# A change to a kernel

A Trainium2 kernel in raw Bass. Each change is traced through the code before it is run; then its result is given, and at the end why.

## The inputs

From the reference program:

~~~python
kernel_name = 'mk_conv_preact_d2_conv_nchw64_r2_781dd5'
~~~

The reference program's inputs, by name, type and shape:

~~~text
x: float32 [8, 32, 128, 128]
L0_conv_w_x_r: float32 [32, 32, 16]
L0_conv_w_x_i: float32 [32, 32, 16]
L0_conv_w_y_r: float32 [32, 32, 16]
L0_conv_w_y_i: float32 [32, 32, 16]
L0_conv_mix_w: float32 [32, 32]
L0_conv_mix_b: float32 [32]
L1_conv_w_om: float32 [27, 32, 3, 3]
L1_conv_b_om: float32 [27]
L1_conv_weight: float32 [32, 32, 3, 3]
L1_conv_bias: float32 [32]
~~~

## The kernel

This version passes the check below. Parts that the changes do not touch are left out, as marked.

~~~python
import itertools
import concourse.bass as bass
from concourse import mybir
from contextlib import ExitStack
fp32 = mybir.dt.float32
fp16 = mybir.dt.float16
i32 = mybir.dt.int32
u32 = mybir.dt.uint32
ALU = mybir.AluOpType
ACT = mybir.ActivationFunctionType
AX = mybir.AxisListType
C = 32
H = W = 128
IPG = 4
P = IPG * C
HW = H * W
MODES = 16
KS = 3
TAPS = KS * KS
REACH = 2
NSH = 2 * REACH + 1
REG_R, REG_C = 8, 16
TILE_R, TILE_C = 2, 8
TOP, LEFT = 3, 4
PADR = TOP + H + TOP
PADC = LEFT + W + LEFT
NT = W // TILE_C
NPAIR = H // TILE_R
PX = TILE_R * W
OMC = 3 * TAPS
OMG = IPG * C
SQ = NSH * NSH
BLK = 32
QUADS = P // BLK
ROUNDS = KS * TILE_R
RB = IPG * KS
RPX = RB * BLK
RW = QUADS * RPX
SLOT = IPG * NT
YXM = 3 * ROUNDS // TILE_R * RB
VGROUPS = [(0, 1, 2), (3, 4, 5), (6, 7, 8), (9, 10, 11), (12, 13), (14, 15)]
TAPC = TAPS * TILE_R * TILE_C
OM_AT, OMT_AT, CONV_AT = 0, 1, 4
T_AT = (1, 2, 3, 5)
HATS_AT = 2
V_ACT = (1, 1, 1, 0, 1, 1)
UNROLL = 2
NV2 = IPG * KS
BN_EPS = 1e-5
XCH = 512
NXC = HW // XCH
RPC = XCH // W
LOADS = 8
XHR = 8
def v_count(act, gi):
    return sum(1 for a in V_ACT[:gi] if a == act)
VN = [v_count(0, len(VGROUPS)), v_count(1, len(VGROUPS))]
def build(nc, g_count, x, wxr, wxi, wyr, wyi, mixt, mixb, womt, bom, wct, biasc,
          dft, inv, ident_d, perm, sel, cols, gtab, out):
    ctx = ExitStack()
    with ctx:
        def sb(name, shape, dt=fp32):
            return ctx.enter_context(nc.sbuf_tensor(name, shape, dt))
        def pb(name, shape, dt=fp32):
            return ctx.enter_context(nc.psum_tensor(name, shape, dt))
        def sem(name):
            return ctx.enter_context(nc.semaphore(name))
        x1_d = nc.dram_tensor("x1_scratch", (g_count * P, HW), fp32, kind="Internal").ap()
        xh_d = nc.dram_tensor("xh_scratch", (g_count * P, PADR * PADC), fp32, kind="Internal").ap()
        xt_d = nc.dram_tensor("xt_scratch", (g_count * IPG * HW, C), fp32, kind="Internal").ap()
        AW = ROUNDS * RW
        VW = NT * TAPC
        UW = TILE_R * 2 * TAPS * IPG * NSH
        OMW = IPG * TILE_R * PADC
# ... lines 75 to 77 left out
        X = [big[:, g * HW:(g + 1) * HW] for g in range(g_count)]
        A, VS, XT = areas[0:2], areas[2:4], areas[4:6]
        PT = areas[6].rearrange("p (s n) -> p s n", s=2)
        PH = areas[6].bitcast(fp16).rearrange("p (s n h) -> p s n h", s=2, h=2)
        U = areas[7].rearrange("p (i m k) -> p i m k", i=TILE_R, k=NSH)
        HT = areas[8].rearrange("p (s i m k) -> p s i m k", s=2, i=TILE_R, k=NSH)
        wino = areas[9].rearrange("p (s b r x) -> p s b r x", s=2, b=IPG, r=TILE_R)
        ident = sb("ident", [P, P])
        dft_s = sb("dft_s", [H, 2 * MODES])
        inv_s = sb("inv_s", [2 * MODES, H])
        wsp = sb("wsp", [C, 4, C * MODES])
        mwb = sb("mwb", [P, P])
        mixb_s = sb("mixb_s", [P, 1])
        wom = sb("wom", [KS * C, KS, C])
        bom_s = sb("bom_s", [OMG, 1])
        wc = sb("wc", [KS * C, KS, C])
        v2 = sb("v2", [KS * C, IPG, KS, PX])
        bias_s = sb("bias_s", [P, 1])
        perm_s = sb("perm_s", [P, P])
        sel_s = sb("sel_s", [P, (TILE_R + KS - 1) * (KS + 1), P], fp16)
        cols_s = sb("cols_s", [P, 4 + NSH])
        stats = sb("stats", [P, NXC, 6])
        mv = sb("mv", [P, 2, 2])
# ... lines 101 to 107 left out
        xx = sb("xx", [P, 2, 2, H])
        wm = sb("wm", [P, 2, P])
        strips = sb("strips", [P, PADC // TILE_C, REG_R, TILE_C])
        zero = sb("zero", [P, TOP * PADC])
        win = sb("win", [P, 2, REG_R, PADC])
        stg = win
        x1r = sb("x1r", [P, 2, PX])
        outs = sb("outs", [P, 2, PX])
        om_s = sb("om_s", [P, PX])
        msk = sb("msk", [P, TILE_R, TAPS * IPG])
        reach = sb("reach", [P, TILE_R, 2 * TAPS * IPG])
        prod = sb("prod", [P, 2, RB, SQ])
        halves = sb("halves", [P, 2, RPX])
        half = halves[:, :, :].rearrange("p s n -> p (s n)").bitcast(fp16) \
# ... lines 122 to 125 left out
        at = [0]
        def take(rows, n, dt=fp32):
            t = big[0:rows, at[0]:at[0] + n]
            at[0] += n
            return t if dt == fp32 else t.bitcast(dt)
# ... lines 131 to 151 left out
        g_val = take(P, 4 * TAPS * C)
        g_tmp = take(P, TAPS * C)
        g_acc = take(P, TAPS * C)
        g_vT = take(KS * C, KS * W)
        g_out = take(C, W)
        pE = pb("pE", [P, QUADS * 512])
        pD = [pE[:, i * 512:(i + 1) * 512] for i in range(2)]
        pH = [pE[:, i * 512:(i + 1) * 512] for i in range(2, 4)]
        pV = [pb(f"pV{i}", [P, 512]) for i in range(2)]
        pM = pb("pM", [P, 512])
        pR = pb("pR", [P, 512])
        ident_ld = sem("ident_ld")
        const_ld = sem("const_ld")
        zeroed = sem("zeroed")
        blocks_ld = sem("blocks_ld")
# ... lines 167 to 187 left out
        norm1 = sem("norm1")
        xh_done = sem("xh_done")
        xh_st = [sem(f"xh_st{i}") for i in range(2)]
        pad_st = sem("pad_st")
        win_ld = [sem(f"win_ld{i}") for i in range(2)]
        wino_ld = [sem(f"wino_ld{i}") for i in range(2)]
        v2_ld = sem("v2_ld")
        x1_ld = [sem(f"x1_ld{i}") for i in range(2)]
        out_st = [sem(f"out_st{i}") for i in range(2)]
        om_done = sem("om_done")
        om_act = sem("om_act")
        omT_done = sem("omT_done")
        sub_done = sem("sub_done")
        reach_done = sem("reach_done")
        msk_done = sem("msk_done")
# ... lines 203 to 210 left out
        e_act = sem("e_act")
        e_dve = sem("e_dve")
        strips_done = sem("strips_done")
        t_done = sem("t_done")
        xt_done = sem("xt_done")
        v_done = sem("v_done")
        v_act = sem("v_act")
        v_dve = sem("v_dve")
        conv_done = sem("conv_done")
        out_ready = sem("out_ready")
        reach_col = sem("reach_col")
        reach_row = sem("reach_row")
        flag_set = sem("flag_set")
        g_const = sem("g_const")
        g_row_ld = sem("g_row_ld")
        g_row_T = sem("g_row_T")
# ... lines 227 to 229 left out
        images = g_count * IPG
        kinds = ("load", "om", "act", "idx", "valT", "copy", "conv", "out", "store", "own")
        g_sem = [{k: sem(f"g_{k}{g}") for k in kinds} for g in range(g_count)]
        g_gather = [[sem(f"g_gather{i}_{m}") for m in range(4)] for i in range(images)]
        OWN = 31
        NCONST = 9
        NBLOCK = 4 * IPG + 2 * KS
        N_XH = H // XHR
        PAIRS = g_count * NPAIR
        LOADROWS = H // LOADS
        LOADCH = NXC // LOADS
        def wait(eng, s, v):
            if not (isinstance(v, int) and v <= 0):
                eng.wait_ge(s, v)
        def steps(eng, step):
            def peeled(first, end):
                for N in range(first, end):
                    step(N, N % 2, [0 <= N - k < PAIRS for k in range(4)], lambda n: divmod(n, NPAIR))
            peeled(0, 4)
            for g in range(g_count):
                first, loops = g * NPAIR + 4, (NPAIR - 5) // UNROLL
                with eng.Fori(0, loops) as j:
                    for q in range(UNROLL):
                        step(j * UNROLL + (first + q), q % 2, [True] * 4,
                             lambda n, g=g: (g, n - g * NPAIR))
                peeled(first + loops * UNROLL, (g + 1) * NPAIR + (4 if g + 1 < g_count else 3))
        def evacuate(q, gi):
            tiles = VGROUPS[gi]
            n = len(tiles)
            dst = VS[q].rearrange("p (k t n) -> p t k n", k=KS, t=NT)[:, tiles[0]:tiles[0] + n]
            return dst, pV[gi % 2][:, 0:n * TAPC].rearrange("p (t k n) -> p t k n", t=n, k=KS)
        def expanded(q, r, h):
            src = pE[:, h * 1024:(h + 1) * 1024].rearrange("p (a n) -> p a n", a=2)[:, :, 0:RPX]
            return A[q][:, r * RW + h * (RW // 2):r * RW + (h + 1) * (RW // 2)] \
                .rearrange("p (a n j) -> p a n j", a=2, j=2), src.rearrange("p a (j n) -> p a n j", j=2)
        def rounds(on, N, q, r, ahead):
            if r + ahead < ROUNDS:
                return (N - 1, 1 - q, r + ahead) if on[1] else None
            return (N, q, r + ahead - ROUNDS) if on[0] else None
        block = ctx.enter_context(nc.Block())
        @block.sync
        def _(sp):
            def load_images(g):
                xg = x[g * IPG:(g + 1) * IPG].rearrange("b c h w -> (b c) (h w)")
                for i in range(LOADS):
                    lo, hi = i * LOADROWS * W, (i + 1) * LOADROWS * W
                    sp.dma_start(X[g][:, lo:hi], xg[:, lo:hi]).then_inc(x_ld[g][i], 16)
            sp.dma_start(ident[:, :], ident_d).then_inc(ident_ld, 16)
            load_images(0)
            for dst, src in ((dft_s[:, :], dft), (inv_s[:, :], inv),
# ... lines 280 to 284 left out
                             (perm_s[:, :], perm), (sel_s[:, :, :], sel)):
                sp.dma_start(dst, src).then_inc(const_ld, 16)
            for g in range(1, g_count):
                load_images(g)
            sp.wait_ge(zeroed, 1)
            for b in range(IPG):
                r, m = slice(b * C, (b + 1) * C), slice(b * C, b * C + OMC)
                sp.dma_start(mwb[r, r], mixt).then_inc(blocks_ld, 16)
                sp.dma_start(mixb_s[r, :], mixb).then_inc(blocks_ld, 16)
                sp.dma_start(bom_s[m, :], bom).then_inc(blocks_ld, 16)
                sp.dma_start(bias_s[r, :], biasc).then_inc(blocks_ld, 16)
            for ky in range(KS):
                r, k = slice(ky * C, (ky + 1) * C), slice(ky * KS, (ky + 1) * KS)
                sp.dma_start(wom[r, :, 0:OMC], womt[k].rearrange("k c m -> c k m")).then_inc(blocks_ld, 16)
                sp.dma_start(wc[r, :, :], wct[k].rearrange("k c o -> c k o")).then_inc(blocks_ld, 16)
            for g in range(g_count):
                for edge in (0, TOP + H):
                    sp.dma_start(xh_d[g * P:(g + 1) * P, edge * PADC:(edge + TOP) * PADC],
                                 zero[:, :]).then_inc(pad_st, 16)
            for g in range(g_count):
                for i in range(LOADS):
                    lo, hi = i * LOADROWS * W, (i + 1) * LOADROWS * W
                    sp.wait_ge(x1_done, g * NXC + (i + 1) * LOADCH)
                    sp.dma_start(x1_d[g * P:(g + 1) * P, lo:hi], X[g][:, lo:hi]).then_inc(x1_st, 16)
                with sp.Fori(0, N_XH // 2) as j:
                    for q in range(2):
# ... lines 311 to 316 left out
            for q in range(2):
                sp.wait_ge(xh_st[q], 16 * (N_XH // 2) * g_count)
            def load_window(n, q, place):
                g, local = place(n)
                wait(sp, strips_done, n - 1)
                src = local * (TILE_R * PADC)
                sp.dma_start(win[:, q, :, :].rearrange("p a b -> p (a b)"),
                             xh_d[g * P:(g + 1) * P, bass.ds(src, REG_R * PADC)]).then_inc(win_ld[q], 16)
                wait(sp, om_done, n - 1)
                for ky in range(KS):
                    rows = xh_d[g * P:(g + 1) * P, bass.ds(src + (TOP - 1 + ky) * PADC, TILE_R * PADC)]
                    sp.dma_start(wino[ky * C:(ky + 1) * C, q, :, :, :].rearrange("c b r x -> c b (r x)"),
                                 rows.rearrange("(b c) n -> c b n", b=IPG)).then_inc(wino_ld[q], 16)
            def step(N, q, on, place):
                if isinstance(N, int) and N == 0:
                    load_window(0, 0, place)
                if not isinstance(N, int) or N + 1 < PAIRS:
                    load_window(N + 1, 1 - q, place)
                if on[3]:
                    g, local = place(N - 3)
                    sp.wait_ge(out_ready, N - 2)
                    sp.dma_start(out[g * P:(g + 1) * P, bass.ds(local * PX, PX)], outs[:, 1 - q, :]) \
                        .then_inc(out_st[1 - q], 16)
                if on[1]:
                    g, local = place(N - 1)
                    wait(sp, out_ready, N - 2)
                    sp.dma_start(x1r[:, 1 - q, :], x1_d[g * P:(g + 1) * P, bass.ds(local * PX, PX)]) \
                        .then_inc(x1_ld[1 - q], 16)
                if on[2]:
                    sp.wait_ge(v_act, (N - 1) * VN[1])
                    sp.wait_ge(v_dve, (N - 1) * VN[0])
                    wait(sp, conv_done, N - 2)
                    for b in range(IPG):
                        for ky in range(KS):
                            sp.dma_start(v2[ky * C:(ky + 1) * C, b, :, :].rearrange("c k n -> c (k n)"),
                                         VS[q][b * C:(b + 1) * C, ky * KS * PX:(ky + 1) * KS * PX]) \
                                .then_inc(v2_ld, 16)
            steps(sp, step)
            for q in range(2):
                sp.wait_ge(out_st[q], 16 * (NPAIR // 2) * g_count)
            sp.wait_ge(flag_set, 1)
            far = sp.value_load(flag_i[0:1, 0:1], min_val=0, max_val=1)
            with sp.If(far > 0):
                sp.dma_start(g_tab, gtab).then_inc(g_const, 16)
                sp.dma_start(g_bom, bom.rearrange("m o -> o m").to_broadcast([P, OMC])).then_inc(g_const, 16)
                sp.dma_start(g_wom, womt.rearrange("k c m -> c k m")).then_inc(g_const, 16)
                sp.dma_start(g_wc, wct.rearrange("(j k) c o -> (k c) j o", j=KS)).then_inc(g_const, 16)
                for g in range(g_count):
                    xt_v = xt_d[g * IPG * HW:(g + 1) * IPG * HW, :].rearrange("(i y x) c -> x y i c", i=IPG, y=H)
# ... lines 366 to 375 left out
                for i in range(images):
                    m = g_sem[i // IPG]
                    at0 = (i % IPG) * H
                    with sp.Fori(0, H) as y:
                        sp.dma_start(g_win.rearrange("p r x -> p (r x)"),
                                     xh_d[i * C:(i + 1) * C, bass.ds(y * PADC + (TOP - 1) * PADC, KS * PADC)]) \
                            .then_inc(m["load"], 16)
                        sp.dma_start(g_x1, x1_d[i * C:(i + 1) * C, bass.ds(y * W, W)]).then_inc(m["load"], 16)
                        sp.wait_ge(m["out"], y + (at0 + 1))
                        sp.nop(nofuse=True)
                        sp.dma_start(out[i * C:(i + 1) * C, bass.ds(y * W, W)], g_out).then_inc(m["store"], 16)
                        sp.wait_ge(m["store"], (y + (at0 + 1)) * 16)
                        sp.nop(nofuse=True)
# ... lines 389 to 394 left out
            def step(N, q, on, place):
                for r in range(ROUNDS):
                    ahead = rounds(on, N, q, r, 3)
                    if ahead:
                        n, qn, rn = ahead
                        i, ky = rn % TILE_R, rn // TILE_R
                        if rn == 0:
                            pool.wait_ge(hats_done, n + 1)
                        wait(pool, high_done, n * ROUNDS + rn - 1)
                        wait(pool, low_done, n * ROUNDS + rn - 1)
                        pool.nop(nofuse=True)
                        o = ky * RB
                        hy = HT[:, qn, i, o:o + RB, :].rearrange("p m (s o) -> p m s o", o=1)
                        hx = HT[:, qn, i, TAPS * IPG + o:TAPS * IPG + o + RB, :] \
                            .rearrange("p m (o s) -> p m o s", o=1)
                        nc.gpsimd.tensor_tensor(
                            prod[:, rn % 2, :, :].rearrange("p m (a b) -> p m a b", a=NSH),
                            hy.to_broadcast([P, RB, NSH, NSH]), hx.to_broadcast([P, RB, NSH, NSH]),
                            ALU.mult).then_inc(prod_done, 1)
                    ahead = rounds(on, N, q, r, 2)
                    if ahead:
                        n, qn, rn = ahead
                        pool.wait_ge(high_done, n * ROUNDS + rn + 1)
                        pool.nop(nofuse=True)
                        nc.gpsimd.tensor_tensor(half[:, rn % 2, :, 0:SQ, 1], prod[:, rn % 2, :, :],
                                                half[:, rn % 2, :, 0:SQ, 0], ALU.subtract).then_inc(low_done, 1)
                    if on[1] and r == 0:
                        n = N - 1
                        pool.wait_ge(win_ld[1 - q], (n - (1 - q)) * 8 + 16)
                        wait(pool, t_done, n * 4)
                        pool.nop(nofuse=True)
                        nc.gpsimd.tensor_copy(strips[:, :, :, :].rearrange("p s r x -> p r s x"),
                                              win[:, 1 - q, :, :].rearrange("p r (s x) -> p r s x", x=TILE_C))                             .then_inc(strips_done, 1)
                    if on[0] and r == HATS_AT:
                        pool.wait_ge(lin_done, N + 1)
                        pool.wait_ge(msk_done, N + 1)
                        pool.nop(nofuse=True)
                        hy = HT[:, q, :, 0:TAPS * IPG, :]
                        m = msk[:, :, :].rearrange("p i (m o) -> p i m o", o=1)
                        nc.gpsimd.tensor_tensor(hy, hy, m.to_broadcast([P, TILE_R, TAPS * IPG, NSH]),
                                                ALU.mult).then_inc(hats_done, 1)
# ... lines 436 to 454 left out
        def _(act):
            act.wait_ge(const_ld, 16 * NCONST)
            def deviation(g, n):
                act.wait_ge(aggr, n * g_count + g + 1)
                nc.scalar.activation(col1[:, g, 5 * n:5 * n + 1], mv[:, g, 1:2], ACT.Sqrt,
                                     bias=cols_s[:, 3:4]).then_inc(sd_done, 1)
            for g in range(g_count):
                deviation(g, 0)
            act.wait_ge(zeroed, 1)
            def normalize(g, j, q):
                nc.scalar.activation(
                    stg[:, q, :, LEFT:LEFT + W],
                    X[g][:, bass.ds(j * (2 * XHR * W) + q * XHR * W, XHR * W)]
                    .rearrange("p (a b) -> p a b", b=W),
                    ACT.Identity, bias=col1[:, g, 7:8], scale=col1[:, g, 6:7]).then_inc(xh_done, 1)
            for g in range(g_count):
                deviation(g, 1)
# ... lines 472 to 479 left out
                        act.wait_ge(xh_st[q], (j + g * (N_XH // 2)) * 16)
                        normalize(g, j, q)
            act.wait_ge(x1_st, 16 * LOADS * g_count)
            act.wait_ge(blocks_ld, 16 * NBLOCK)
            def step(N, q, on, place):
                for r in range(ROUNDS):
                    ahead = rounds(on, N, q, r, 2)
                    if ahead:
                        n, qn, rn = ahead
                        act.wait_ge(prod_done, n * ROUNDS + rn + 1)
                        wait(act, pt_done, n * ROUNDS + rn - 1)
                        nc.scalar.activation(half[:, rn % 2, :, 0:SQ, 0], prod[:, rn % 2, :, :],
                                             ACT.Copy).then_inc(high_done, 1)
                    if on[1]:
                        act.wait_ge(e_done, (N - 1) * ROUNDS + (r + 1))
                        if r == 0:
                            wait(act, v_done, (N - 2) * len(VGROUPS))
                        nc.scalar.activation(*expanded(1 - q, r, 0), ACT.Copy).then_inc(e_act, 1)
                    if on[0] and r == OM_AT:
                        act.wait_ge(om_done, N + 1)
                        wait(act, omT_done, N)
                        nc.scalar.activation(
                            om_s[:, :].rearrange("p (i j t) -> p i j t", i=TILE_R, t=NT),
                            pM[:, 0:PX].rearrange("p (i t j) -> p i j t", i=TILE_R, t=NT),
                            ACT.Identity, bias=bom_s[:, 0:1]).then_inc(om_act, 1)
                    if on[0] and r == OMT_AT + 1:
                        u = U.rearrange("p i m k -> p (i m k)")
                        act.wait_ge(sub_done, N + 1)
                        nc.scalar.activation(u, u, ACT.Abs).then_inc(abs_done, 1)
                        act.wait_ge(abs_done, N + 1)
                        wait(act, prod_done, (N - 1) * ROUNDS)
                        nc.scalar.activation(HT[:, q, :, :, :].rearrange("p i m k -> p (i m k)"), u, ACT.Relu,
                                             bias=cols_s[:, 1:2], scale=-1.0).then_inc(lin_done, 1)
                    if on[2] and V_ACT[r]:
                        act.wait_ge(v_done, (N - 2) * len(VGROUPS) + (r + 1))
                        if v_count(1, r) == 0:
                            wait(act, v2_ld, (N - 3) * (16 * NV2))
                        nc.scalar.activation(*evacuate(q, r), ACT.Copy).then_inc(v_act, 1)
                    if on[0] and r == OMT_AT:
                        act.wait_ge(omT_done, N + 1)
                        wait(act, hats_done, N)
                        nc.scalar.activation(
                            msk[:, :, :],
                            pM[:, 0:PX].rearrange("p (i m) -> p i m", i=TILE_R)[:, :, 2 * TAPS * IPG:3 * TAPS * IPG],
                            ACT.Sigmoid).then_inc(msk_done, 1)
                    if on[1] and r in T_AT:
                        k = T_AT.index(r)
                        act.wait_ge(t_done, (N - 1) * 4 + (k + 1))
                        if k == 0:
                            wait(act, v_done, (N - 3) * len(VGROUPS) + len(VGROUPS))
                        nc.scalar.activation(XT[1 - q][:, k * 512:(k + 1) * 512], pR[:, :],
                                             ACT.Copy).then_inc(xt_done, 1)
# ... lines 532 to 542 left out
        def _(dve):
            own = [0]
            def link(ins):
                own[0] += 1
                ins.then_inc(dve_own, 1)
                dve.wait_ge(dve_own, own[0])
# ... lines 549 to 608 left out
            for g in range(g_count):
                with dve.Fori(0, NXC // 2) as j:
                    for q in range(2):
# ... lines 612 to 621 left out
                        nc.vector.bn_stats(stats[:, bass.ds(k, 1), :].rearrange("p a b -> p (a b)"),
                                           X[g][:, bass.ds(j * (2 * XCH) + q * XCH, XCH)]).then_inc(x1_done, 1)
                dve.wait_ge(x1_done, (g + 1) * NXC)
                dve.wait_ge(sd_done, g_count)
# ... lines 626 to 633 left out
            def turn(n, rn):
                dve.wait_ge(low_done, n * ROUNDS + (rn + 1))
                wait(dve, e_done, n * ROUNDS + (rn - 1))
                nc.vector.transpose(PT[:, rn % 2, :], halves[:, rn % 2, :]) \
                    .then_inc(pt_done, 1)
            def step(N, q, on, place):
                for r in range(ROUNDS):
                    ahead = rounds(on, N, q, r, 1)
                    if ahead:
                        n, qn, rn = ahead
                        turn(n, rn)
                    if on[1]:
                        dve.wait_ge(e_done, (N - 1) * ROUNDS + (r + 1))
                        if r == 0:
                            wait(dve, v_done, (N - 2) * len(VGROUPS))
                        nc.vector.tensor_copy(*expanded(1 - q, r, 1)).then_inc(e_dve, 1)
                    if on[0] and r == OMT_AT:
                        dve.wait_ge(msk_done, N + 1)
                        wait(dve, lin_done, N)
                        wait(dve, reach_done, N)
                        off = pM[:, 0:PX].rearrange("p (i m) -> p i m", i=TILE_R)[:, :, 0:2 * TAPS * IPG]
                        shape = [P, TILE_R, 2 * TAPS * IPG, NSH]
                        grid = cols_s[:, 4:4 + NSH].rearrange("p (a b k) -> p a b k", a=1, b=1)
                        nc.vector.tensor_tensor(U,
                                                off.rearrange("p i (m o) -> p i m o", o=1).to_broadcast(shape),
                                                grid.to_broadcast(shape), ALU.subtract).then_inc(sub_done, 1)
                    if on[0] and r == HATS_AT:
                        dve.wait_ge(abs_done, N + 1)
                        nc.vector.tensor_tensor(reach[:, :, :], U[:, :, :, REACH], reach[:, :, :],
                                                ALU.max).then_inc(reach_done, 1)
                    if on[2] and not V_ACT[r]:
                        dve.wait_ge(v_done, (N - 2) * len(VGROUPS) + (r + 1))
                        if v_count(0, r) == 0:
                            wait(dve, v2_ld, (N - 3) * (16 * NV2))
                        nc.vector.tensor_copy(*evacuate(q, r)).then_inc(v_dve, 1)
                    if on[3] and r == CONV_AT:
                        n = N - 3
                        dve.wait_ge(conv_done, n + 1)
                        dve.wait_ge(x1_ld[1 - q], (n - (1 - q)) * 8 + 16)
                        m = (n - (1 - q)) * 8
                        if not (isinstance(m, int) and m == 0):
                            dve.wait_ge(out_st[1 - q], m)
                        nc.vector.scalar_tensor_tensor(out=outs[:, 1 - q, :], in0=pM[:, PX:2 * PX],
                                                       scalar=bias_s[:, 0:1], in1=x1r[:, 1 - q, :],
                                                       op0=ALU.add, op1=ALU.add).then_inc(out_ready, 1)
            steps(dve, step)
            dve.wait_ge(reach_done, NPAIR * g_count)
            link(nc.vector.tensor_reduce(rmax[:, :], reach[:, :, :].rearrange("p a b -> p (a b)"), AX.X, ALU.max))
            nc.vector.tensor_tensor(rmax[:, :], rmax[:, :], cols_s[:, 2:3], ALU.min).then_inc(reach_col, 1)
            dve.wait_ge(reach_row, 1)
            link(nc.vector.tensor_reduce(flag[:, 0:1], pM[0:1, 0:P], AX.X, ALU.max))
# ... lines 685 to 688 left out
            with dve.If(far > 0):
                dve.wait_ge(g_const, 64)
                for g in range(g_count):
                    with dve.Fori(0, H) as r:
                        dve.wait_ge(g_row_T, r + (g * H + 1))
                        nc.vector.tensor_copy(g_rowT, pM[:, 0:P]).then_inc(g_row_copied, 1)
                def v4(t):
                    return t.rearrange("p (a d k) -> p a d k", a=2, d=2)
# ... lines 697 to 701 left out
                        def chain(ins):
                            done[0] += 1
                            ins.then_inc(m["own"], 1)
                            dve.wait_ge(m["own"], y * OWN + (at0 * OWN + done[0]))
# ... lines 706 to 757 left out
        def _(pe):
# ... lines 759 to 761 left out
                def add_rows(k, start, stop):
                    return mm(pD[g][:, :], ident[:, :], X[g][:, bass.ds(k * XCH, XCH)], start=start, stop=stop)
# ... lines 764 to 814 left out
            def mix(g, j, q):
                mm(pD[q][:, :], wm[:, g, :], X[g][:, bass.ds(j * (2 * XCH) + q * XCH, XCH)],
                   start=True, stop=True).then_inc(mix_done, 1)
            for g in range(g_count):
                first = 0
# ... lines 820 to 823 left out
                with pe.Fori(first, NXC // 2) as j:
                    for q in range(2):
                        pe.wait_ge(x1_rows, j * 2 + (g * NXC + q - 1))
                        mix(g, j, q)
            pe.wait_ge(blocks_ld, 16 * NBLOCK)
            def expand(n, rn):
                pe.wait_ge(pt_done, n * ROUNDS + (rn + 1))
                wait(pe, e_act, n * ROUNDS + rn)
                wait(pe, e_dve, n * ROUNDS + rn)
                i, ky = rn % TILE_R, rn // TILE_R
                for ox in range(KS + 1):
                    slots = [(kx, ox - kx) for kx in range(KS - 1, -1, -1) if 0 <= ox - kx < 2]
                    for h, u in itertools.product(range(2), range(QUADS)):
                        part = slice(u * BLK, (u + 1) * BLK)
                        src = PH[part, rn % 2, :, h].rearrange("p (b m) -> p b m", b=IPG)
                        dst = pE[:, u * 512:u * 512 + RPX]
                        at = [(KS - 1 - kx) * BLK + j * NT for kx, j in slots]
                        to = [j * KS * SLOT + kx * SLOT for kx, j in slots]
                        if len(slots) == 1:
                            rhs = src[:, :, at[0]:at[0] + NT]
                            o = dst[:, to[0]:to[0] + SLOT]
                        else:
                            e = to[1] - to[0]
                            rhs = PH[part, rn % 2, :, h].rearrange("p (b a m) -> p a b m", b=IPG, a=2)
                            rhs = rhs[:, :, :, at[0]:at[0] + NT]
                            o = dst[:, to[0]:to[0] + 2 * e].rearrange("p (h n) -> p h n", h=2)[:, :, 0:SLOT]
                        last = mm(o, sel_s[part, (i + ky) * (KS + 1) + ox, :], rhs, start=(h == 0), stop=(h == 1))
                last.then_inc(e_done, 1)
            def step(N, q, on, place):
                for r in range(ROUNDS):
                    if on[1]:
                        expand(N - 1, r)
                    if on[2]:
                        n = N - 2
                        tiles = VGROUPS[r]
                        if r == 0:
                            pe.wait_ge(e_act, n * ROUNDS + ROUNDS)
                            pe.wait_ge(e_dve, n * ROUNDS + ROUNDS)
                            pe.wait_ge(xt_done, n * 4 + 4)
                        before = r - 2 if r >= 2 else len(VGROUPS) - 2 + r
                        a = V_ACT[before]
                        wait(pe, (v_dve, v_act)[a], (n if r >= 2 else n - 1) * VN[a] + v_count(a, before) + 1)
                        av = A[q].rearrange("p (m n j) -> p n m j", n=SLOT, j=2)
                        for t in tiles:
                            o = (t - tiles[0]) * TAPC
                            for b in range(IPG):
                                last = mm(pV[r % 2][b * C:(b + 1) * C, o:o + TAPC],
                                          XT[q][:, t * P + b * C:t * P + (b + 1) * C],
                                          av[:, b * NT + t, :, :], start=True, stop=True)
                        last.then_inc(v_done, 1)
                    if on[0] and r == OM_AT:
                        wait(pe, sub_done, N)
                        wait(pe, msk_done, N)
                        wait(pe, out_ready, N - 3)
                        pe.wait_ge(wino_ld[q], (N - q) * (8 * KS) + 16 * KS)
                        for kx in range(KS):
                            x0 = LEFT - 1 + kx
                            for b in range(IPG):
                                last = mm(pM[b * C:(b + 1) * C, 0:PX], wom[:, kx, :],
                                          wino[0:KS * C, q, b, :, x0:x0 + W],
                                          start=(kx == 0), stop=(kx == KS - 1))
                        last.then_inc(om_done, 1)
                    if on[3] and r == CONV_AT:
                        n = N - 3
                        pe.wait_ge(v2_ld, (n + 1) * (16 * NV2))
                        wait(pe, out_ready, n)
                        if on[0]:
                            pe.wait_ge(sub_done, N + 1)
                            pe.wait_ge(msk_done, N + 1)
                        for kx in range(KS):
                            for b in range(IPG):
                                last = mm(pM[b * C:(b + 1) * C, PX:2 * PX]
                                          .rearrange("p (i t j) -> p t i j", i=TILE_R, t=NT), wc[:, kx, :],
                                          v2[:, b, :, :].rearrange("p k n -> p (k n)")
                                          .rearrange("p (m k j) -> p m k j", k=KS, j=2)[:, :, kx, :],
                                          start=(kx == 0), stop=(kx == KS - 1))
                        last.then_inc(conv_done, 1)
                    if on[0] and r == OMT_AT:
                        pe.wait_ge(om_act, N + 1)
                        for i in range(TILE_R):
                            last = mm(pM[:, i * P:(i + 1) * P], om_s[:, i * W:(i + 1) * W], perm_s[:, :],
                                      start=True, stop=True)
                        last.then_inc(omT_done, 1)
                    if on[1] and r in T_AT:
                        n = N - 1
                        t4 = T_AT.index(r)
                        wait(pe, xt_done, n * 4 + t4)
                        if t4 == 0:
                            pe.wait_ge(strips_done, n + 1)
                        for u in range(4):
                            t = 4 * t4 + u
                            last = nc.tensor.transpose(pR[:, u * P:(u + 1) * P],
                                                       strips[:, t:t + 2, :, :].rearrange("p s r x -> p (s r x)"),
                                                       ident[:, :])
                        last.then_inc(t_done, 1)
            steps(pe, step)
            pe.wait_ge(reach_col, 1)
            pe.wait_ge(out_ready, NPAIR * g_count)
            nc.tensor.transpose(pM[0:1, 0:P], rmax[:, :], ident[:, :]).then_inc(reach_row, 1)
            pe.wait_ge(flag_set, 1)
            far = pe.value_load(flag_i[0:1, 0:1], min_val=0, max_val=1)
            with pe.If(far > 0):
                pe.wait_ge(g_const, 64)
                for g in range(g_count):
                    with pe.Fori(0, H) as r:
                        pe.wait_ge(g_row_ld, (r + (g * H + 1)) * 16)
                        nc.tensor.transpose(pM[:, 0:P], g_row, ident[:, :]).then_inc(g_row_T, 1)
                for i in range(images):
                    m = g_sem[i // IPG]
# ... lines 933 to 989 left out
def kernel(x, L0_conv_w_x_r, L0_conv_w_x_i, L0_conv_w_y_r, L0_conv_w_y_i, L0_conv_mix_w, L0_conv_mix_b,
# ... lines 991 to 1009 left out
    args = [nc.dram_tensor("in_" + k, arrays[k].shape, mybir.dt.from_np(arrays[k].dtype),
                           kind="ExternalInput").ap() for k in names]
    out = nc.dram_tensor("out", (n * C, HW), fp32, kind="ExternalOutput").ap()
# ... lines 1013 to 1016 left out
~~~

## The check

Each version is built for the chip and then run in the instruction-level simulator with its race detector on. The run must end, and the outputs must be finite and agree with the reference within bounds. A version can fail by a data race, a semaphore race, a deadlock, NaN or inf, wrong values, a read of memory that it has not written, or a refusal by the build. The simulator fills memory that was never written with NaN and refuses most reads of bytes that still belong to an earlier tile.

## Change 1, to the kernel above

~~~diff
--- before.py
+++ after.py
@@ -40,12 +40,11 @@
 YXM = 3 * ROUNDS // TILE_R * RB
 VGROUPS = [(0, 1, 2), (3, 4, 5), (6, 7, 8), (9, 10, 11), (12, 13), (14, 15)]
 TAPC = TAPS * TILE_R * TILE_C
-OM_AT, OMT_AT, CONV_AT = 0, 1, 4
+OM_AT, OMT_AT = 0, 1
 T_AT = (1, 2, 3, 5)
 HATS_AT = 2
 V_ACT = (1, 1, 1, 0, 1, 1)
 UNROLL = 2
-NV2 = IPG * KS
 BN_EPS = 1e-5
 XCH = 512
 NXC = HW // XCH
@@ -90,8 +89,7 @@
         mixb_s = sb("mixb_s", [P, 1])
         wom = sb("wom", [KS * C, KS, C])
         bom_s = sb("bom_s", [OMG, 1])
-        wc = sb("wc", [KS * C, KS, C])
-        v2 = sb("v2", [KS * C, IPG, KS, PX])
+        wc = sb("wc", [P, TAPS, C])
         bias_s = sb("bias_s", [P, 1])
         perm_s = sb("perm_s", [P, P])
         sel_s = sb("sel_s", [P, (TILE_R + KS - 1) * (KS + 1), P], fp16)
@@ -111,8 +109,8 @@
         zero = sb("zero", [P, TOP * PADC])
         win = sb("win", [P, 2, REG_R, PADC])
         stg = win
-        x1r = sb("x1r", [P, 2, PX])
-        outs = sb("outs", [P, 2, PX])
+        x1r = sb("x1r", [P, 2 * PX])
+        outs = sb("outs", [P, IPG, W])
         om_s = sb("om_s", [P, PX])
         msk = sb("msk", [P, TILE_R, TAPS * IPG])
         reach = sb("reach", [P, TILE_R, 2 * TAPS * IPG])
@@ -155,6 +153,7 @@
         g_vT = take(KS * C, KS * W)
         g_out = take(C, W)
         pE = pb("pE", [P, QUADS * 512])
+        pC = pE[:, :].rearrange("p (a n) -> p a n", a=QUADS)[:, :, RPX:RPX + W]
         pD = [pE[:, i * 512:(i + 1) * 512] for i in range(2)]
         pH = [pE[:, i * 512:(i + 1) * 512] for i in range(2, 4)]
         pV = [pb(f"pV{i}", [P, 512]) for i in range(2)]
@@ -191,9 +190,8 @@
         pad_st = sem("pad_st")
         win_ld = [sem(f"win_ld{i}") for i in range(2)]
         wino_ld = [sem(f"wino_ld{i}") for i in range(2)]
-        v2_ld = sem("v2_ld")
-        x1_ld = [sem(f"x1_ld{i}") for i in range(2)]
-        out_st = [sem(f"out_st{i}") for i in range(2)]
+        x1_ld = sem("x1_ld")
+        out_st = sem("out_st")
         om_done = sem("om_done")
         om_act = sem("om_act")
         omT_done = sem("omT_done")
@@ -217,7 +215,8 @@
         v_act = sem("v_act")
         v_dve = sem("v_dve")
         conv_done = sem("conv_done")
-        out_ready = sem("out_ready")
+        out_act = sem("out_act")
+        out_dve = sem("out_dve")
         reach_col = sem("reach_col")
         reach_row = sem("reach_row")
         flag_set = sem("flag_set")
@@ -233,7 +232,7 @@
         g_gather = [[sem(f"g_gather{i}_{m}") for m in range(4)] for i in range(images)]
         OWN = 31
         NCONST = 9
-        NBLOCK = 4 * IPG + 2 * KS
+        NBLOCK = 5 * IPG + KS
         N_XH = H // XHR
         PAIRS = g_count * NPAIR
         LOADROWS = H // LOADS
@@ -256,8 +255,8 @@
         def evacuate(q, gi):
             tiles = VGROUPS[gi]
             n = len(tiles)
-            dst = VS[q].rearrange("p (k t n) -> p t k n", k=KS, t=NT)[:, tiles[0]:tiles[0] + n]
-            return dst, pV[gi % 2][:, 0:n * TAPC].rearrange("p (t k n) -> p t k n", t=n, k=KS)
+            dst = VS[q].rearrange("p (k t n) -> p t k n", k=TAPS, t=NT)[:, tiles[0]:tiles[0] + n]
+            return dst, pV[gi % 2][:, 0:n * TAPC].rearrange("p (t k n) -> p t k n", t=n, k=TAPS)
         def expanded(q, r, h):
             src = pE[:, h * 1024:(h + 1) * 1024].rearrange("p (a n) -> p a n", a=2)[:, :, 0:RPX]
             return A[q][:, r * RW + h * (RW // 2):r * RW + (h + 1) * (RW // 2)] \
@@ -293,10 +292,10 @@
                 sp.dma_start(mixb_s[r, :], mixb).then_inc(blocks_ld, 16)
                 sp.dma_start(bom_s[m, :], bom).then_inc(blocks_ld, 16)
                 sp.dma_start(bias_s[r, :], biasc).then_inc(blocks_ld, 16)
+                sp.dma_start(wc[r, :, :], wct.rearrange("k c o -> c k o")).then_inc(blocks_ld, 16)
             for ky in range(KS):
                 r, k = slice(ky * C, (ky + 1) * C), slice(ky * KS, (ky + 1) * KS)
                 sp.dma_start(wom[r, :, 0:OMC], womt[k].rearrange("k c m -> c k m")).then_inc(blocks_ld, 16)
-                sp.dma_start(wc[r, :, :], wct[k].rearrange("k c o -> c k o")).then_inc(blocks_ld, 16)
             for g in range(g_count):
                 for edge in (0, TOP + H):
                     sp.dma_start(xh_d[g * P:(g + 1) * P, edge * PADC:(edge + TOP) * PADC],
@@ -332,28 +331,20 @@
                     load_window(0, 0, place)
                 if not isinstance(N, int) or N + 1 < PAIRS:
                     load_window(N + 1, 1 - q, place)
-                if on[3]:
+                if on[3] and q == 0:
+                    g, local = place(N - 4)
+                    sp.wait_ge(out_act, N - 2)
+                    sp.wait_ge(out_dve, N - 2)
+                    rows = out[g * P:(g + 1) * P, bass.ds(local * PX, 2 * PX)] \
+                        .rearrange("(b o) (r x) -> r o b x", b=IPG, x=W)
+                    for k in range(2 * TILE_R):
+                        sp.dma_start(rows[k], outs[k * C:(k + 1) * C, :, :]).then_inc(out_st, 16)
+                if on[2] and q == 1:
                     g, local = place(N - 3)
-                    sp.wait_ge(out_ready, N - 2)
-                    sp.dma_start(out[g * P:(g + 1) * P, bass.ds(local * PX, PX)], outs[:, 1 - q, :]) \
-                        .then_inc(out_st[1 - q], 16)
-                if on[1]:
-                    g, local = place(N - 1)
-                    wait(sp, out_ready, N - 2)
-                    sp.dma_start(x1r[:, 1 - q, :], x1_d[g * P:(g + 1) * P, bass.ds(local * PX, PX)]) \
-                        .then_inc(x1_ld[1 - q], 16)
-                if on[2]:
-                    sp.wait_ge(v_act, (N - 1) * VN[1])
-                    sp.wait_ge(v_dve, (N - 1) * VN[0])
-                    wait(sp, conv_done, N - 2)
-                    for b in range(IPG):
-                        for ky in range(KS):
-                            sp.dma_start(v2[ky * C:(ky + 1) * C, b, :, :].rearrange("c k n -> c (k n)"),
-                                         VS[q][b * C:(b + 1) * C, ky * KS * PX:(ky + 1) * KS * PX]) \
-                                .then_inc(v2_ld, 16)
+                    wait(sp, conv_done, N - 3)
+                    sp.dma_start(x1r[:, :], x1_d[g * P:(g + 1) * P, bass.ds(local * PX, 2 * PX)]).then_inc(x1_ld, 16)
             steps(sp, step)
-            for q in range(2):
-                sp.wait_ge(out_st[q], 16 * (NPAIR // 2) * g_count)
+            sp.wait_ge(out_st, 64 * (NPAIR // 2) * g_count)
             sp.wait_ge(flag_set, 1)
             far = sp.value_load(flag_i[0:1, 0:1], min_val=0, max_val=1)
             with sp.If(far > 0):
@@ -483,6 +474,11 @@
             act.wait_ge(blocks_ld, 16 * NBLOCK)
             def step(N, q, on, place):
                 for r in range(ROUNDS):
+                    if on[3] and q == 0 and r == 1:
+                        act.wait_ge(conv_done, N - 2)
+                        wait(act, out_st, (N - 4) * 32)
+                        nc.scalar.activation(outs[:, 0:2, :], pC[:, 0:2, :], ACT.Identity,
+                                             bias=bias_s[:, 0:1]).then_inc(out_act, 2)
                     ahead = rounds(on, N, q, r, 2)
                     if ahead:
                         n, qn, rn = ahead
@@ -512,8 +508,8 @@
                                              bias=cols_s[:, 1:2], scale=-1.0).then_inc(lin_done, 1)
                     if on[2] and V_ACT[r]:
                         act.wait_ge(v_done, (N - 2) * len(VGROUPS) + (r + 1))
-                        if v_count(1, r) == 0:
-                            wait(act, v2_ld, (N - 3) * (16 * NV2))
+                        if v_count(1, r) == 0 and q == 0:
+                            wait(act, conv_done, N - 2)
                         nc.scalar.activation(*evacuate(q, r), ACT.Copy).then_inc(v_act, 1)
                     if on[0] and r == OMT_AT:
                         act.wait_ge(omT_done, N + 1)
@@ -638,6 +634,11 @@
                     .then_inc(pt_done, 1)
             def step(N, q, on, place):
                 for r in range(ROUNDS):
+                    if on[3] and q == 0 and r == 1:
+                        dve.wait_ge(conv_done, N - 2)
+                        wait(dve, out_st, (N - 4) * 32)
+                        nc.vector.tensor_scalar(outs[:, 2:4, :], pC[:, 2:4, :], bias_s[:, 0:1], None,
+                                                ALU.add).then_inc(out_dve, 2)
                     ahead = rounds(on, N, q, r, 1)
                     if ahead:
                         n, qn, rn = ahead
@@ -663,19 +664,9 @@
                                                 ALU.max).then_inc(reach_done, 1)
                     if on[2] and not V_ACT[r]:
                         dve.wait_ge(v_done, (N - 2) * len(VGROUPS) + (r + 1))
-                        if v_count(0, r) == 0:
-                            wait(dve, v2_ld, (N - 3) * (16 * NV2))
+                        if v_count(0, r) == 0 and q == 0:
+                            wait(dve, conv_done, N - 2)
                         nc.vector.tensor_copy(*evacuate(q, r)).then_inc(v_dve, 1)
-                    if on[3] and r == CONV_AT:
-                        n = N - 3
-                        dve.wait_ge(conv_done, n + 1)
-                        dve.wait_ge(x1_ld[1 - q], (n - (1 - q)) * 8 + 16)
-                        m = (n - (1 - q)) * 8
-                        if not (isinstance(m, int) and m == 0):
-                            dve.wait_ge(out_st[1 - q], m)
-                        nc.vector.scalar_tensor_tensor(out=outs[:, 1 - q, :], in0=pM[:, PX:2 * PX],
-                                                       scalar=bias_s[:, 0:1], in1=x1r[:, 1 - q, :],
-                                                       op0=ALU.add, op1=ALU.add).then_inc(out_ready, 1)
             steps(dve, step)
             dve.wait_ge(reach_done, NPAIR * g_count)
             link(nc.vector.tensor_reduce(rmax[:, :], reach[:, :, :].rearrange("p a b -> p (a b)"), AX.X, ALU.max))
@@ -853,6 +844,25 @@
                 for r in range(ROUNDS):
                     if on[1]:
                         expand(N - 1, r)
+                    if on[3] and q == 0 and r == 0:
+                        pe.wait_ge(v_act, (N - 2) * VN[1])
+                        pe.wait_ge(v_dve, (N - 2) * VN[0])
+                        pe.wait_ge(x1_ld, N * 8 - 16)
+                        wait(pe, out_act, N - 4)
+                        wait(pe, out_dve, N - 4)
+                        pe.nop(nofuse=True)
+                        for k in range(TAPS + 1):
+                            kx, ky = divmod(k, KS)
+                            for b, d, i in itertools.product(range(IPG), range(2), range(TILE_R)):
+                                c, row = slice(b * C, (b + 1) * C), d * TILE_R + i
+                                if k < TAPS:
+                                    w, rhs = wc[c, ky * KS + kx, :], VS[d][c, k * PX:(k + 1) * PX] \
+                                        .rearrange("p (t i x) -> p i t x", t=NT, i=TILE_R)[:, i]
+                                else:
+                                    w, rhs = ident[c, c], x1r[c, row * W:(row + 1) * W].rearrange("p (t x) -> p t x", t=NT)
+                                last = mm(pC[row * C:(row + 1) * C, b, :].rearrange("p (t x) -> p t x", t=NT), w, rhs,
+                                          start=(k == 0), stop=(k == TAPS))
+                        last.then_inc(conv_done, 2)
                     if on[2]:
                         n = N - 2
                         tiles = VGROUPS[r]
@@ -863,18 +873,18 @@
                         before = r - 2 if r >= 2 else len(VGROUPS) - 2 + r
                         a = V_ACT[before]
                         wait(pe, (v_dve, v_act)[a], (n if r >= 2 else n - 1) * VN[a] + v_count(a, before) + 1)
-                        av = A[q].rearrange("p (m n j) -> p n m j", n=SLOT, j=2)
+                        av = A[q].rearrange("p (r k n j) -> p n r k j", k=KS, n=SLOT, j=2)
                         for t in tiles:
                             o = (t - tiles[0]) * TAPC
                             for b in range(IPG):
-                                last = mm(pV[r % 2][b * C:(b + 1) * C, o:o + TAPC],
+                                last = mm(pV[r % 2][b * C:(b + 1) * C, o:o + TAPC]
+                                          .rearrange("p (k m j) -> p m k j", k=KS, j=2),
                                           XT[q][:, t * P + b * C:t * P + (b + 1) * C],
-                                          av[:, b * NT + t, :, :], start=True, stop=True)
+                                          av[:, b * NT + t, :, :, :], start=True, stop=True)
                         last.then_inc(v_done, 1)
                     if on[0] and r == OM_AT:
                         wait(pe, sub_done, N)
                         wait(pe, msk_done, N)
-                        wait(pe, out_ready, N - 3)
                         pe.wait_ge(wino_ld[q], (N - q) * (8 * KS) + 16 * KS)
                         for kx in range(KS):
                             x0 = LEFT - 1 + kx
@@ -883,21 +893,6 @@
                                           wino[0:KS * C, q, b, :, x0:x0 + W],
                                           start=(kx == 0), stop=(kx == KS - 1))
                         last.then_inc(om_done, 1)
-                    if on[3] and r == CONV_AT:
-                        n = N - 3
-                        pe.wait_ge(v2_ld, (n + 1) * (16 * NV2))
-                        wait(pe, out_ready, n)
-                        if on[0]:
-                            pe.wait_ge(sub_done, N + 1)
-                            pe.wait_ge(msk_done, N + 1)
-                        for kx in range(KS):
-                            for b in range(IPG):
-                                last = mm(pM[b * C:(b + 1) * C, PX:2 * PX]
-                                          .rearrange("p (i t j) -> p t i j", i=TILE_R, t=NT), wc[:, kx, :],
-                                          v2[:, b, :, :].rearrange("p k n -> p (k n)")
-                                          .rearrange("p (m k j) -> p m k j", k=KS, j=2)[:, :, kx, :],
-                                          start=(kx == 0), stop=(kx == KS - 1))
-                        last.then_inc(conv_done, 1)
                     if on[0] and r == OMT_AT:
                         pe.wait_ge(om_act, N + 1)
                         for i in range(TILE_R):
@@ -918,7 +913,8 @@
                         last.then_inc(t_done, 1)
             steps(pe, step)
             pe.wait_ge(reach_col, 1)
-            pe.wait_ge(out_ready, NPAIR * g_count)
+            pe.wait_ge(out_act, NPAIR * g_count)
+            pe.wait_ge(out_dve, NPAIR * g_count)
             nc.tensor.transpose(pM[0:1, 0:P], rmax[:, :], ident[:, :]).then_inc(reach_row, 1)
             pe.wait_ge(flag_set, 1)
             far = pe.value_load(flag_i[0:1, 0:1], min_val=0, max_val=1)
~~~

### Trace

1. The diff, hunk by hunk.
 - Constants: `CONV_AT` and `NV2` go.
 - SBUF: `wc` becomes [128, 9, 32], `v2` goes, `x1r` becomes [128, 512], `outs` becomes [128, 4, 128].
 - PSUM: `pC` is new, a view of `pE` at columns `RPX:RPX + W` of each of its four banks.
 - Semaphores: `v2_ld` goes, `x1_ld` and `out_st` become single, and `out_ready` becomes `out_act` and `out_dve`. `NBLOCK` changes.
 - `evacuate` and the PE's V matmuls use a tap-major layout of `VS`.
 - SP: `wc` loads per image, stores and x1 loads once per two pairs, no `v2` copies.
 - ACT and DVE: a new `pC` read at even N, r == 1, and the waits before writing `VS` change.
 - PE: a new convolution at even N, r == 0, straight from `VS`. The old one in `pM` goes, with its waits. The end waits change.

2. Sizes. `RPX` = 12*32 = 384, and 384 + 128 = 512, so `pC` ends exactly at the bank end. `v2` freed 12288 bytes per partition and `wc` grew by 768, so space is no issue.

3. `NBLOCK`. Each of 4 images issues 5 DMAs (20) and each ky issues one (3). That gives 23 = 5*4 + 3, which agrees.

4. V layout. `A[q]` is filled as (round, u, kx, slot, j), since `expanded` puts `(j n)` into `n j` with n = kx*64 + slot. The new view `"p (r k n j) -> p n r k j"` has r = 24 = 6 rounds * 4 u, k = 3, j = 2. The output view `(k m j)` reordered to m, k, j places the value at kx*48 + m*2 + j. With m = (ky*2 + i)*4 + u this is (kx*3 + ky)*16 + i*8 + u*2 + j. `evacuate` then takes k = 9 taps of 16 columns. The convolution reads tap k at `k * PX`, splits `(t i x)`, and uses `kx, ky = divmod(k, KS)` with weight `ky * KS + kx`. Taps and weights match.

5. Output placement. Row d*2 + i goes to partitions 32*row, image b to bank b. `outs[k * C:(k + 1) * C]` is [o, b, x], and `rows[k]` is o, b, x with 512 = 4*128 columns. The bias depends only on o and is repeated every 32 partitions, so `bias_s` still serves. `ident[c, c]` is a 32x32 identity, adding x1 as the tenth term. The residual is not lost.

6. Is the accumulation spoiled? Each (b, row) is its own bank and quadrant, so ten matmuls accumulate alone. `expand(N - 1, 0)` is finished in issue order before and `expand(N - 1, 1)` comes after, and matmuls complete in program order on the PE. Row tile b writes only bank b, so two row tiles never share a bank here. The sums are right.

7. Counts, first trips. `on[3]` first holds at N = 3, q = 1, so the first convolution is N = 4, pairs 0 and 1. It waits for `v_act` 2*5 = 10, `v_dve` 2, and `x1_ld` 4*8 - 16 = 16. The x1 load occurs at N = 3 (`on[2]`, q = 1) with place(0). It gives `conv_done` 2. ACT and DVE wait for N - 2 = 2 and each add 2. SP waits for 2, then stores with 4*16 = 64. At N = 6: `x1_ld` 32, `out_act` 2, `out_st` 64, all reachable. The x1 load at N = 5 waits for `conv_done` 2, so x1r is not overwritten early.

8. Middle and last. For g = 1 the Fori starts at N = 68, and place(64) gives local 0. A last step N = PAIRS + 2 is even and has `on[3]`. It covers PAIRS - 2 and PAIRS - 1, with `x1_ld` needed at 8*PAIRS = 16*(PAIRS/2). The final `out_st` is 64*32*g_count and `out_act` ends at PAIRS. No wait is out of reach, and no cycle is seen: the N = 4 waits of SP rest on PE r = 0, which rests on SP's N = 3 load.

9. Is `VS` overwritten before the convolution reads it? At N = 4 ACT waits for `conv_done` 2 at r == 0. DVE does so at r == 3, its only V group. N = 5 writes `VS[1]` later on the same queues. This closes on `wait(act, conv_done, N - 2)` and its DVE twin.

10. Who else touches the banks of `pC`? `expanded` reads `pE` columns 0:384, ACT in banks 0 and 1, DVE in banks 2 and 3. At N = 4, r = 0 the PE runs `expand(3, 0)`, whose last matmul raises `e_done` to 19. ACT waits for `(N - 1) * ROUNDS + (r + 1)` = 19 and reads banks 0 and 1, and DVE reads 2 and 3. The PE goes on to the convolution. Its waits are `v_act` 10, `v_dve` 2, `x1_ld` 16, and `out_act`/`out_dve` 0 (skipped). Does any imply `e_act` 19? The V evacuations counted there belong to steps 2 and 3, before round 18's `e_act` copy in ACT's queue. None does. So the PE writes banks 0 to 3, all quadrants, at columns 384:512, unordered with those reads at columns 0:384.

11. Do disjoint columns help? The Trainium skill's PSUM page says a TensorE write with a ScalarE or VectorE read of one bank and quadrant collides even on disjoint columns, and that guarding must be by bank and quadrant. They do not help.

12. The reverse side. At N = 4, r = 1 ACT reads `pC[:, 0:2, :]` before its own round-1 `expanded`. The PE's `expand(3, 1)` waits for `pt_done` and for `e_act` and `e_dve` 19, which the round-0 copies meet. It does not wait for `out_act` 2. So the PE writes banks 0 to 3 at columns 0:384 while ACT and DVE may read `pC`. This is a second unordered pair, again the same banks. ACT against DVE is clean: banks 0-1 against 2-3.

13. How likely is an overlap in time? The convolution is 10*16 = 160 matmuls of 128 columns, started right behind `e_done`. The ACT copy of 768 elements starts on that same increment. They overlap on nearly any schedule. The removed code ordered such pairs in `pM`: its convolution at columns PX:2*PX waited for `sub_done` and `msk_done` of readers at 0:PX, and the OM matmuls waited for `out_ready`. The new code has no counterpart for `pE`.

14. Remaining: `pM` now holds only 0:PX in the loop, so dropping `out_ready` there is sound. The operands of the new `activation` and `tensor_scalar` are fp32, with one PSUM input and an SBUF output, which is legal.

15. Weighing. Values, counts and layouts hold. The one fault is the missing order by bank between the convolution and the round-0 readers of `pE`, first met at N = 4, and its mirror with `expand(N - 1, 1)`. The forecast is a PSUM bank conflict. The doubt is whether the detector judges by bank or by bytes.

Verdict before the run: it fails with a data race (chance of passing: 27 in 100).

### Result

The version failed with a data race.

~~~text
PsumBankConflict: PSUM bank conflict (core 0): PE WRITE(pE) and the earlier Activation READ(pE) both use PSUM bank 0, partitions 0-31, and nothing orders them: the earlier instruction is Activation instruction #114 and engine PE is only synchronized with Activation instructions through #111.
Prior Instruction I-3026 : ACT Activation wait:S[v_done]>=R[Activation_tmp_3023] out=[dt.float32@big_set+9216:[[32768, 128], [1, 768]]] in=[dt.float32@pE_set:[[2048, 128], [512, 2], [1, 192], [192, 2]], 0, 1, 0] func=ActivationFunctionType.Copy  update:S[e_act]++1
Current Instruction I-8437 :  PE Matmult out=[dt.float32@pE_set+384:[[2048, 32], [1, 128]]] in=[dt.float32@big_set+18432:[[32768, 32], [16, 16], [1, 8]], dt.float32@wc_set:[[288, 32], [1, 32]]] start_tensor_calc=True stop_tensor_calc=False tile_size=(32, 32) tile_position=(0, 0) 
~~~

## Trying a fix

Steps 10 and 12 already found this fault. The PE write at pE_set+384 is the convolution's `pC`; the earlier read, Activation #114, is round 0's `expanded` copy updating `e_act`, while PE is synchronized only through #111. The mirror pair, `expand(N - 1, 1)` against the `pC` reads, needs its own wait.

~~~diff
--- before.py
+++ after.py
@@ -844,4 +844,8 @@
                 for r in range(ROUNDS):
                     if on[1]:
+                        if on[3] and q == 0 and r == 1:
+                            pe.wait_ge(out_act, N - 2)
+                            pe.wait_ge(out_dve, N - 2)
+                            pe.nop(nofuse=True)
                         expand(N - 1, r)
                     if on[3] and q == 0 and r == 0:
@@ -851,4 +855,7 @@
                         wait(pe, out_act, N - 4)
                         wait(pe, out_dve, N - 4)
+                        if on[1]:
+                            pe.wait_ge(e_act, (N - 1) * ROUNDS + 1)
+                            pe.wait_ge(e_dve, (N - 1) * ROUNDS + 1)
                         pe.nop(nofuse=True)
                         for k in range(TAPS + 1):
~~~

At N = 4 the convolution now waits for `e_act` and `e_dve` 19, and `expand(3, 1)` for `out_act` and `out_dve` 2, so both directions are ordered by bank. All four counts need only PE work already issued. `on[1]` keeps the last convolution from awaiting a missing round. The main risk is a second fault that this one hid, or a limit on waits or registers; neither shows in the printed lines. Chance of passing: 85 in 100.

The patched version passed the check.

The pass confirms that the wait on `e_act` orders the reported pair; by the code, the wait on `e_dve` does the same for the DVE copies from banks 2 and 3. The patched version was not run on a chip. By the code, the waits on `out_act` and `out_dve` close the mirror pair, which no run tested alone. The patch cures the fault with no more order than the shared banks need. It gives up the overlap of the convolution with the round-0 copies, and of `expand(N - 1, 1)` with the `pC` reads. No other printed place needs mending. "need only PE work already issued" leaves out that from N = 6 `out_act` and `out_dve` also need SP's stores, through `out_st`.

## Why change 1 failed

PSUM is guarded by bank and quadrant, not by byte, as the Trainium skill's PSUM page states. Before the change `pE` held only expansions in the loop, and `expand` itself waits for the previous round's copies; the convolution was ordered against the readers of its own bank, `pM`. If the accesses overlap on a chip, the page measures error 1004 and wrong read data, on disjoint columns too.

The trace in hindsight. The forecast was right, by the right cause, and steps 10 and 11 decided it. One detail of step 10 is wrong: at N = 4 the waits on `out_act` and `out_dve` are not skipped, because N is a loop value there and `wait` skips only an int. They are issued with the value 0 and order nothing, so the conclusion stands. The result settles the doubt in step 15: the detector judges by bank and partitions. Step 12's pair, `expand(3, 1)` against the `pC` reads, is in no message; by the code it is real, and the patched version orders it. Step 13's overlap in time is an estimate, not run on a chip.

To carry over. When a matmul result is moved into unused columns of a PSUM bank that other engines still read or write, check by bank and quadrant that each TensorE write is ordered against every such access, before it and after it.
